# A change to a kernel

A Trainium2 kernel in Tile for eight cores. Each change is traced through the code before it is run; then its result is given, and at the end why.

## The inputs

From the reference program:

~~~python
kernel_name = 'mk_adj_resnorm_d1_adj_r2_d9d0b1'
_drawn_inputs = setup_float32
def setup_float32(seed: int=0):
    np.random.seed(seed)
    _w = jnp.asarray
    def _rec_inputs():
        import jax
        import jax.numpy as jnp
        _gk = jax.random.key(0)
        x = -0.0005207 + 1.001 * jax.random.normal(jax.random.fold_in(_gk, 1), (8192, 128), jnp.float32)
        _a = jax.random.bernoulli(jax.random.fold_in(_gk, 2), 0.000488281, (8192, 8192))
        _a = jnp.logical_or(_a, jnp.swapaxes(_a, -1, -2))
        _a = jnp.logical_or(_a, jnp.eye(8192, dtype=bool))
        _af = _a.astype(jnp.float32)
        adj = _af
        return (x, adj)
    x, adj = _rec_inputs()
    def _L0_gnn_setup():
        import jax, jax.numpy as jnp
        import numpy as np
        NEG_INF = -9000000000000000.0
        NEG_SLOPE = 0.2
        key = jax.random.key(0)
        k1, k2, k3, k4 = jax.random.split(key, 4)
        N, d_in, d_out = (4096, 128, 128)
        x = jax.random.normal(k1, (N, d_in), dtype=jnp.float32)
        adj = jax.random.randint(k2, (N, N), 0, 2).astype(jnp.float32)
        W = jax.random.normal(k3, (d_in, d_out), dtype=jnp.float32) * (1.0 / np.sqrt(d_in))
        a = jax.random.normal(k4, (2 * d_out,), dtype=jnp.float32) * (1.0 / np.sqrt(2 * d_out))
        return {'x': x, 'adj': adj, 'W': W, 'a': a}
    _L0_gnn_all = _L0_gnn_setup()
    _L0_gnn_in = {k: v for k, v in _L0_gnn_all.items() if k in ('W', 'a')}
    del _L0_gnn_all
    return {'x': x, 'adj': adj, 'L0_gnn_W': _L0_gnn_in['W'], 'L0_gnn_a': _L0_gnn_in['a']}
def setup_float32(seed=0):
    import zlib
    import numpy as np
    out = dict(_drawn_inputs(seed))
    spreads = {}
    factors = {}
    for name, (base, spread) in spreads.items():
        noise = np.random.default_rng([zlib.crc32(name.encode()), seed]).standard_normal(out[name].shape)
        drawn = base * np.exp(spread * noise) if base else spread * noise
        out[name] = jnp.asarray(drawn.astype(out[name].dtype))
    for name, factor in factors.items():
        out[name] = (out[name] * factor).astype(out[name].dtype)
    return out
def setup_inputs():
    return {k: jnp.asarray(v).astype(jnp.bfloat16) for k, v in setup_float32(0).items()}
~~~

## The kernel

This version passes the check below.

~~~python
from concourse import bass, mybir
from concourse.libnrt import PhysicalAddress, get_dma_mask_from_physical, logical_to_physical_core_id
BF = mybir.dt.bfloat16
F32 = mybir.dt.float32
Alu = mybir.AluOpType
Act = mybir.ActivationFunctionType
AX = mybir.AxisListType
ENG = mybir.EngineType
D = 128
R = 1024
RT = R // 128
U = 32
NP = 4
PC = 2
NO = RT // PC
LIM = 40.0
LOGK = -40.0
RCLAMP = 2.718281828 ** (0.8 * LIM + 0.5 + LOGK)
def input_shard_spec():
    return {"adj": (("core_a", "core_b", "hbm"), None), "x": (("core_a", "core_b", "hbm"), None)}
def kernel(tc, ins, outs):
    nc = tc.nc
    x, adj, W, a = ins["x"], ins["adj"], ins["L0_gnn_W"], ins["L0_gnn_a"]
    out = outs[0]
    SYNC = mybir.DependencyInfo(mybir.DependencyClass.Sync, mybir.DependencyReason.DATA)
    LAG = 4
    order = [(0, c) for c in range(LAG)]
    for c in range(LAG, 16):
        order += [(0, c), (1, c - LAG)]
    order += [(1, c) for c in range(16 - LAG, 16)]
    POOL_UNITS = {1, 3, 5, 7, 10, 12, 14, 17, 19, 21, 23}
    NBUF = 15
    with (
        tc.sbuf_pool(name="const", bufs=1) as cp,
        tc.sbuf_pool(name="adjp", bufs=NBUF) as ap_,
        tc.sbuf_pool(name="work", bufs=3) as wp,
        tc.psum_pool(name="psum", bufs=1) as pp,
        tc.manual_schedule(),
    ):
        def const(name, shape, dtype=F32):
            return cp.tile(shape, dtype, name=name)
        x_own = const("x_own", [128, RT, D], BF)
        w_sb = const("w_sb", [128, D], BF)
        a_sb = const("a_sb", [128, 2, D], BF)
        ident = const("ident", [128, 128], BF)
        ident_f = const("ident_f", [128, 128])
        zero = const("zero", [128, 512], BF)
        mhalf = const("mhalf", [128, PC])
        logk = const("logk", [128, 1])
        prod = const("prod", [128, 2, D])
        wa = const("wa", [128, 2])
        wa4 = const("wa4", [128, 4], BF)
        wlo = const("wlo", [128, 2])
        wsb = const("wsb", [128, 2, 128], BF)
        wmean = const("wmean", [128, 1])
        wc = const("wc", [128, D], BF)
        xT = [const(f"xT{al}", [128, 2, 64, 4], BF) for al in range(2)]
        xTn = [xT[n // 4][:].rearrange("d h q t -> d (h q t)")[:, n % 4 * 128:n % 4 * 128 + 128] for n in range(RT)]
        xTo = [xT[al][:].rearrange("d h q t -> d t (h q)") for al in range(2)]
        xw_own = [const(f"xw_own{k}", [128, 2, D], BF) for k in range(NP)]
        xw = const("xw", [128, NP, 8, 2, D], BF)
        t_own = const("t_own", [128, RT])
        c_own = const("c_own", [128, RT])
        tcol = const("tcol", [128, 8, RT])
        s_own = const("s_own", [128, RT])
        ts0 = const("ts0", [128, RT, 4])
        rb = const("rb", [128, 2, 2, 256], BF)
        b_col = const("b_col", [128, 8, RT])
        adjd = const("adjd", [128, RT], BF)
        ro = const("ro", [128, RT])
        bo = const("bo", [128, RT])
        nod = const("nod", [128, RT])
        dfix = const("dfix", [128, RT])
        dg = const("dg", [128, RT, 128], BF)
        rec = const("rec", [128, D + 1])
        every = const("every", [128, 8, RT, D], BF)
        y_all = const("y_all", [128, RT, D], BF)
        xc = const("xc", [128, RT, D])
        xs = const("xs", [128, RT])
        xm = const("xm", [128, RT])
        zs = const("zs", [128, RT, 2, 64])
        v = const("v", [128, RT, D])
        vj = const("vj", [128, PC, D], BF)
        ss = const("ss", [128, RT])
        rstd = const("rstd", [128, RT])
        rs = const("rs", [128, RT])
        nc.sync.dma_start(out=x_own[:].rearrange("p (a t) d -> p a t d", a=2), in_=x[:, :].rearrange("(a p t) d -> p a t d", a=2, t=4))
        nc.scalar.dma_start(out=w_sb[:], in_=W[:, :])
        nc.sync.dma_start(out=a_sb[:], in_=a[:].rearrange("(o k d) -> o k d", o=1, k=2).to_broadcast([128, 2, D]))
        adj_v = adj[:, :].rearrange("(a p t) (r k j) -> p a t k r j", a=2, t=4, r=8, k=NP)
        adj_t = []
        def load_adj(after=None):
            u = len(adj_t)
            at = ap_.tile([128, 4, 2, 256], BF, name="at")
            al, c = order[u]
            k, r = c // 4, c % 4 * 2
            ld = nc.sync.dma_start(out=at[:], in_=adj_v[:, al, :, k, r:r + 2, :])
            if after is not None:
                tc.add_manual_dep(ld.ins, after.ins.name, SYNC, reason="behind the exchange")
            adj_t.append(at)
        for _ in range(2):
            load_adj()
        pid = nc.sync.partition_id()
        nc.gpsimd.memset(ident[:], 1.0)
        nc.gpsimd.affine_select(out=ident[:], in_=ident[:], pattern=[[-1, 128]], compare_op=Alu.is_equal,
                                fill=0.0, base=0, channel_multiplier=1)
        nc.vector.memset(zero[:], 0.0)
        nc.vector.memset(logk[:], LOGK)
        nc.vector.memset(mhalf[:], -0.5)
        nc.vector.tensor_copy(ident_f[:], ident[:])
        zT = pp.tile([128, 2, 512], F32, name="zT")
        sc = zT[:, 0, 0:RT * 4].rearrange("p (n k) -> p n k", k=4)
        for _ in range(6):
            nc.tensor.matmul(zT[:, 1, :], zero[:, 0:128], zero[:], start=True, stop=True)
        nc.vector.tensor_tensor(prod[:], a_sb[:], w_sb[:].rearrange("p (o d) -> p o d", o=1).to_broadcast([128, 2, D]),
                                Alu.mult)
        nc.vector.tensor_reduce(out=wa[:], in_=prod[:], axis=AX.X, op=Alu.add)
        pt = pp.tile([128, 2, 8, 128], BF, name="pta", bufs=3)
        for h in range(2):
            for k in range(4):
                nc.tensor.transpose(pt[:, h, k, :], x_own[:, h * 4 + k, :], ident[:])
        nc.vector.tensor_copy(xTo[0], pt[:, 0, 0:4])
        nc.scalar.copy(xTo[1], pt[:, 1, 0:4])
        nc.vector.tensor_copy(wa4[:, 0:2], wa[:])
        nc.vector.tensor_tensor(wlo[:], wa[:], wa4[:, 0:2], Alu.subtract)
        nc.vector.tensor_copy(wa4[:, 2:4], wlo[:])
        for n in range(RT):
            nc.tensor.matmul(sc[:, n, :], xTn[n], wa4[:], start=True, stop=True)
        for k in range(2):
            nc.vector.tensor_scalar(wsb[:, k, :], zero[:, 0:128], wa4[:, 2 * k:2 * k + 1], None, Alu.add)
        nc.vector.tensor_reduce(out=wmean[:], in_=w_sb[:], axis=AX.X, op=Alu.add)
        nc.vector.tensor_copy(ts0[:], sc)
        t_inst = nc.vector.tensor_tensor(t_own[:], ts0[:, :, 1], ts0[:, :, 3], Alu.add)
        nc.vector.tensor_scalar(wmean[:], wmean[:], -1.0 / D, None, Alu.mult)
        nc.vector.tensor_scalar(wc[:], w_sb[:], wmean[:], None, Alu.add)
        nc.scalar.activation(c_own[:], t_own[:], Act.Exp, scale=0.2)
        pw = pp.tile([128, 2, 4, D], F32, name="pta", bufs=3)
        sbc = pp.tile([128, 2, 512], F32, name="pta", bufs=3)
        def mm_xw(n):
            nc.tensor.matmul(pw[:, n // 4, n % 4, :], xTn[n], wc[:], start=True, stop=True)
        mm_xw(0)
        mm_xw(1)
        for al in range(2):
            for h in range(2):
                for k in range(2):
                    nc.tensor.matmul(sbc[:, al, h * 256:(h + 1) * 256], wsb[:, k, :],
                                     xT[al][:, h].rearrange("d q t -> d t q"),
                                     start=k == 0, stop=k == 1)
        for n in range(2, RT):
            mm_xw(n)
        def evac_xw(k, engine):
            c = c_own[:, 2 * k:2 * k + 2]
            if engine is nc.vector:
                nc.vector.tensor_copy(xw_own[k][:, :, D - 1], c)
            else:
                nc.scalar.copy(xw_own[k][:, :, D - 1], c)
            for e in range(2):
                n = 2 * k + e
                src, dst = pw[:, n // 4, n % 4, 0:D - 1], xw_own[k][:, e, 0:D - 1]
                if engine is nc.vector:
                    last = nc.vector.tensor_scalar(dst, src, c[:, e:e + 1], None, Alu.mult)
                else:
                    last = nc.scalar.activation(dst, src, Act.Copy, scale=c[:, e:e + 1])
            return last
        e_inst = evac_xw(0, nc.vector)
        ccm = tc.collective(replica_groups=[list(range(8))], shared_outs=[tcol[:], xw[:], every[:]], sems=1 + NP + NO)
        cc = ccm.__enter__()
        inc = cc.remote_dma_broadcast_einops(tcol[:], t_own[:], remote_sem=cc.sems[0], repeat="R p f -> S p R f")
        def send_xw(k):
            inc = cc.remote_dma_broadcast_einops(
                xw[:, k].rearrange("p r e d -> p r (e d)"), xw_own[k][:].rearrange("p n d -> p (n d)"),
                remote_sem=cc.sems[1 + k], repeat="R p f -> S p R f")
            cc.wait_inc(cc.sems[1 + k], inc, acquire=[xw[:, k]])
        send_xw(0)
        cc.wait_inc(cc.sems[0], inc, acquire=[tcol[:]])
        for al in range(2):
            rba = rb[:, al].rearrange("p h f -> p (h f)")
            nc.scalar.activation(rba, sbc[:, al, :], Act.Exp, bias=logk[:], scale=-0.8)
            nc.vector.tensor_scalar(rba, rba, RCLAMP, None, Alu.min)
        nc.scalar.activation(b_col[:], tcol[:], Act.Exp, bias=logk[:], scale=0.8)
        evac_xw(1, nc.vector)
        evac_xw(2, nc.scalar)
        evac_xw(3, nc.scalar)
        nc.gpsimd.tensor_copy(rec[:, 0:D - 1], ident_f[:, 0:D - 1])
        nc.gpsimd.tensor_scalar(rec[:, D - 1:D], ident_f[:, D - 1:D], 1.0, None, Alu.subtract)
        nc.gpsimd.tensor_copy(rec[:, D:D + 1], ident_f[:, D - 1:D])
        jobs = [
            lambda: nc.vector.tensor_tensor(s_own[:], ts0[:, :, 0], ts0[:, :, 2], Alu.add),
            lambda: nc.scalar.activation(ro[:], s_own[:], Act.Exp, bias=logk[:], scale=-0.8),
            lambda: nc.scalar.activation(bo[:], t_own[:], Act.Exp, bias=logk[:], scale=0.8),
            lambda: nc.vector.tensor_scalar(ro[:], ro[:], RCLAMP, None, Alu.min),
            lambda: nc.vector.tensor_scalar(nod[:], adjd[:], 0.0, None, Alu.is_le),
            lambda: nc.vector.tensor_tensor(bo[:], bo[:], ro[:], Alu.max),
            lambda: nc.vector.tensor_tensor(dfix[:], bo[:], nod[:], Alu.mult),
        ]
        for n in range(RT):
            jobs.append(lambda n=n: nc.scalar.activation(dg[:, n, :], ident[:], Act.Copy, scale=dfix[:, n:n + 1]))
        for t in range(RT):
            jobs.append(lambda t=t: nc.scalar.activation(xc[:, t, :], x_own[:, t, :], Act.Copy, accum_out=xs[:, t:t + 1]))
        jobs.append(lambda: nc.scalar.mul(xm[:], xs[:], -1.0 / D))
        for t in range(RT):
            jobs.append(lambda t=t: nc.scalar.activation(xc[:, t, :], x_own[:, t, :], Act.Identity, bias=xm[:, t:t + 1]))
        pts, pTs, gts = {}, {}, {}
        def tile_of(c, e):
            return c // 4, c % 4 * 2 + e // 2, e % 2
        def stage_tr(u):
            at = adj_t[u]
            pt = pp.tile([128, 2, 4, 4, 64], BF, name="pta", bufs=3)
            for e in range(4):
                for t in range(4):
                    for h in range(2):
                        q = slice(h * 64, (h + 1) * 64)
                        nc.tensor.transpose(pt[:, h, e, t, :], at[q, t, e // 2, e % 2 * 128:e % 2 * 128 + 128], ident[q, q])
            pts[u] = pt
        def stage_g(u):
            al, c = order[u]
            if al:
                return
            gt = wp.tile([128, 2, 2, 4, 256], BF, name="gt", bufs=LAG + 2)
            for e in range(4):
                k, r, e2 = tile_of(c, e)
                n = 2 * k + e2
                nc.vector.tensor_scalar(gt[:, :, :, e, :].rearrange("p a h f -> p (a h) f"),
                                        rb[:].rearrange("p a h f -> p (a h) f"), b_col[:, r, n:n + 1], None, Alu.max)
            gts[c] = gt
        def stage_ew(u):
            al, c = order[u]
            pT = wp.tile([128, 2, 4, 256], BF, name="pT", bufs=7)
            g = gts[c][:, al].rearrange("p h e r -> p (h e r)")
            f = lambda ap: ap.rearrange("p h e r -> p (h e r)")
            pin = pts[u][:].rearrange("p h e t q -> p (h e t q)")
            if u in POOL_UNITS:
                av = wp.tile([128, 2048], BF, name="av", bufs=2)
                nc.scalar.activation(av[:], pin, Act.Sign)
                last = nc.gpsimd.tensor_tensor(f(pT[:]), av[:], g, Alu.mult)
            else:
                last = nc.vector.tensor_tensor(f(pT[:]), pin, g, Alu.min)
            pTs[u] = pT
            return last
        done = [0, 0]
        def stage_mm(u):
            al, c = order[u]
            for e in range(4):
                k, r, e2 = tile_of(c, e)
                nc.tensor.matmul(zT[:, al, :], xw[:, k, r, e2, :], pTs[u][:, :, e, :],
                                 start=(not done[al] and e == 0), stop=(done[al] == 15 and e == 3))
            done[al] += 1
            if done[al] == 12:
                for n in range(4 * al, 4 * al + 4):
                    h, q0 = n % 4 // 2, n % 2 * 32
                    z = zT[:, al, h * 256:(h + 1) * 256].rearrange("d (t q) -> d t q", q=64)
                    nc.tensor.matmul(
                        z[:, :, q0:q0 + 32], xw_own[n // 2][:, n % 2, :], dg[:, n, :].rearrange("k (q t) -> k t q", t=4),
                        start=False, stop=False, skip_group_check=True)
        out_v = out[:, :].rearrange("(r a p t) d -> p a r t d", r=8, a=2, t=4)
        def evac_z(al):
            t4 = slice(al * 4, al * 4 + 4)
            zv = zT[:, al, :].rearrange("p (h t q) -> p h t q", h=2, q=64)
            nc.scalar.copy(zs[:, t4, 0, :], zv[:, 0])
            nc.vector.tensor_copy(zs[:, t4, 1, :], zv[:, 1])
        def residual(c):
            ph = pp.tile([128, PC, 512], F32, name="pta", bufs=3)
            for k in range(PC):
                t = c * PC + k
                nc.tensor.matmul(ph[:, k, 0:D + 1], zs[:, t, :, :].rearrange("p h q -> p (h q)"), rec[:], start=True, stop=True)
            nc.vector.reciprocal(rs[:, c * PC:(c + 1) * PC], ph[:, :, D])
            for k in range(PC):
                t = c * PC + k
                nc.vector.scalar_tensor_tensor(v[:, t, :], ph[:, k, 0:D], rs[:, t:t + 1], xc[:, t, :], Alu.mult, Alu.add)
                nc.scalar.activation(vj[:, k, :], v[:, t, :], Act.Square, accum_out=ss[:, t:t + 1])
        def scale(c):
            ts_ = slice(c * PC, (c + 1) * PC)
            nc.gpsimd.tensor_scalar(rstd[:, ts_], ss[:, ts_], 1.0 / D, 1e-5, Alu.mult, Alu.add)
            nc.gpsimd.tensor_tensor(rstd[:, ts_], rstd[:, ts_], mhalf[:], Alu.pow)
        def finish(c):
            for k in range(PC):
                t = c * PC + k
                nc.vector.tensor_scalar(y_all[:, t, :], v[:, t, :], rstd[:, t:t + 1], None, Alu.mult)
        def to_rank0(cs):
            for arm in tc.SwitchCoreId([ENG.Pool, ENG.SP]):
                rank = arm.logical % 8
                first = arm.logical - rank
                node = arm.node_id_4
                dst = logical_to_physical_core_id(first, node)
                for c in cs:
                    ts_ = slice(c * PC, (c + 1) * PC)
                    al, t0 = c * PC // 4, c * PC % 4
                    sem = cc.sems[1 + NP + c]
                    if rank:
                        pa = PhysicalAddress.from_phys(dst, node_id=node)
                        cc.remote_dma(every[:, rank, ts_, :], y_all[:, ts_, :], remote_sem=sem, pid=pa.pnc, routing_id=pa.rid,
                                      dma_engine_mask=get_dma_mask_from_physical(int(arm) % 128, dst))
                    else:
                        inc = sum(bin(get_dma_mask_from_physical(logical_to_physical_core_id(first + r, node), dst)).count("1")
                                  for r in range(1, 8))
                        cc.wait_inc(sem, inc, acquire=[every[:, 1:8, ts_, :]])
                        nc.sync.dma_start(out=out_v[:, al, 0, t0:t0 + PC, :], in_=y_all[:, ts_, :])
                        nc.sync.dma_start(out=out_v[:, al, 1:8, t0:t0 + PC, :], in_=every[:, 1:8, ts_, :])
        load_adj(after=t_inst)
        nc.sync.dma_start(
            out=adjd[:], in_=adj[:, :].flatten()[bass.ds(pid * R, R, 8 * R + 1)].rearrange("(n p) -> p n", n=RT))
        for _ in range(2):
            load_adj()
        pieces = {3: 1, 7: 2, 12: 3}
        half = [lambda: (evac_z(0), residual(0), scale(0)), lambda: (residual(1), scale(1), finish(0)),
                lambda: (finish(1), to_rank0([0, 1]))]
        sched, evs = {}, {}
        for u in range(U):
            sched.setdefault(u // 2 + (3 if u in POOL_UNITS else 1), []).append(u)
        for b in range(U // 2 + 3):
            us = [u for u in (2 * b, 2 * b + 1) if u < U]
            for u in us:
                stage_tr(u)
            for u in sorted(us, key=lambda u: u not in POOL_UNITS) if b else []:
                stage_g(u)
            for u in sorted(us, key=lambda u: u not in POOL_UNITS) if b else us:
                if b == 0:
                    stage_g(u)
                evs[u] = stage_ew(u)
                if u in pieces:
                    send_xw(pieces[u])
                    load_adj(after=evs[u - 2])
            while len(adj_t) < min(U, [8, 8, 14, 14, 14, 20, 20][b] if b < 7 else U, 2 * b + 2 + NBUF):
                load_adj()
            if b >= 2:
                for _ in range(min(3, len(jobs))):
                    jobs.pop(0)()
            for u in sched.get(b, []):
                stage_mm(u)
            if done[0] == 16 and half:
                half.pop(0)()
        evac_z(1)
        residual(2)
        residual(3)
        scale(2)
        scale(3)
        finish(2)
        to_rank0([2])
        finish(3)
        to_rank0([3])
        ccm.__exit__(None, None, None)
~~~

## The check

Each version is built for the chip and then run in the instruction-level simulator with its race detector on. The run must end, and the outputs must be finite and agree with the reference within bounds. A version can fail by a data race, a semaphore race, a deadlock, NaN or inf, wrong values, a read of memory that it has not written, or a refusal by the build. The simulator fills memory that was never written with NaN and refuses most reads of bytes that still belong to an earlier tile. Tile gives a tile its slot at its first write; tiles of one tag take their slots in the order in which the code first writes them, while other ready work may be reordered; a deadlock over slots is found when the kernel is built.

## Change 1, to the kernel above

~~~diff
--- before.py
+++ after.py
@@ -28,8 +28,8 @@
     for c in range(LAG, 16):
         order += [(0, c), (1, c - LAG)]
     order += [(1, c) for c in range(16 - LAG, 16)]
-    POOL_UNITS = {1, 3, 5, 7, 10, 12, 14, 17, 19, 21, 23}
-    NBUF = 15
+    POOL_UNITS = {0, 3, 5, 7, 10, 12, 14, 17, 19, 21, 23}
+    NBUF = 14
     with (
         tc.sbuf_pool(name="const", bufs=1) as cp,
         tc.sbuf_pool(name="adjp", bufs=NBUF) as ap_,
@@ -66,6 +66,7 @@
         ts0 = const("ts0", [128, RT, 4])
         rb = const("rb", [128, 2, 2, 256], BF)
         b_col = const("b_col", [128, 8, RT])
+        nb_col = const("nb_col", [128, 8, RT])
         adjd = const("adjd", [128, RT], BF)
         ro = const("ro", [128, RT])
         bo = const("bo", [128, RT])
@@ -136,17 +137,17 @@
         nc.scalar.activation(c_own[:], t_own[:], Act.Exp, scale=0.2)
         pw = pp.tile([128, 2, 4, D], F32, name="pta", bufs=3)
         sbc = pp.tile([128, 2, 512], F32, name="pta", bufs=3)
+        def pw_of(n):
+            return zT[:, 1, n * 128:(n + 1) * 128] if n < 2 else pw[:, n // 4, n % 4, :]
         def mm_xw(n):
-            nc.tensor.matmul(pw[:, n // 4, n % 4, :], xTn[n], wc[:], start=True, stop=True)
-        mm_xw(0)
-        mm_xw(1)
+            nc.tensor.matmul(pw_of(n), xTn[n], wc[:], start=True, stop=True)
         for al in range(2):
             for h in range(2):
                 for k in range(2):
                     nc.tensor.matmul(sbc[:, al, h * 256:(h + 1) * 256], wsb[:, k, :],
                                      xT[al][:, h].rearrange("d q t -> d t q"),
                                      start=k == 0, stop=k == 1)
-        for n in range(2, RT):
+        for n in range(RT):
             mm_xw(n)
         def evac_xw(k, engine):
             c = c_own[:, 2 * k:2 * k + 2]
@@ -156,7 +157,7 @@
                 nc.scalar.copy(xw_own[k][:, :, D - 1], c)
             for e in range(2):
                 n = 2 * k + e
-                src, dst = pw[:, n // 4, n % 4, 0:D - 1], xw_own[k][:, e, 0:D - 1]
+                src, dst = pw_of(n)[:, 0:D - 1], xw_own[k][:, e, 0:D - 1]
                 if engine is nc.vector:
                     last = nc.vector.tensor_scalar(dst, src, c[:, e:e + 1], None, Alu.mult)
                 else:
@@ -177,10 +178,11 @@
             rba = rb[:, al].rearrange("p h f -> p (h f)")
             nc.scalar.activation(rba, sbc[:, al, :], Act.Exp, bias=logk[:], scale=-0.8)
             nc.vector.tensor_scalar(rba, rba, RCLAMP, None, Alu.min)
+        evac_xw(1, nc.vector)
+        evac_xw(2, nc.vector)
+        evac_xw(3, nc.vector)
         nc.scalar.activation(b_col[:], tcol[:], Act.Exp, bias=logk[:], scale=0.8)
-        evac_xw(1, nc.vector)
-        evac_xw(2, nc.scalar)
-        evac_xw(3, nc.scalar)
+        nc.scalar.activation(nb_col[:], b_col[:], Act.Copy, scale=-1.0)
         nc.gpsimd.tensor_copy(rec[:, 0:D - 1], ident_f[:, 0:D - 1])
         nc.gpsimd.tensor_scalar(rec[:, D - 1:D], ident_f[:, D - 1:D], 1.0, None, Alu.subtract)
         nc.gpsimd.tensor_copy(rec[:, D:D + 1], ident_f[:, D - 1:D])
@@ -217,12 +219,20 @@
             if al:
                 return
             gt = wp.tile([128, 2, 2, 4, 256], BF, name="gt", bufs=LAG + 2)
+            gts[c] = gt
             for e in range(4):
                 k, r, e2 = tile_of(c, e)
                 n = 2 * k + e2
+                if c < LAG:
+                    nc.vector.tensor_scalar(gt[:, 0, :, e, :], rb[:, 0], b_col[:, r, n:n + 1], None, Alu.max)
+                    gjobs.append((c, lambda r=r, n=n: dif.append(wp.tile([128, 2, 256], F32, name="dif", bufs=2)) or
+                                 nc.scalar.activation(dif[-1][:], rb[:, 1], Act.Relu, bias=nb_col[:, r, n:n + 1])))
+                    gjobs.append((c, lambda r=r, n=n, e=e: nc.scalar.activation(
+                        gt[:, 1, :, e, :], dif[-1][:], Act.Identity, bias=b_col[:, r, n:n + 1])))
+                    continue
                 nc.vector.tensor_scalar(gt[:, :, :, e, :].rearrange("p a h f -> p (a h) f"),
                                         rb[:].rearrange("p a h f -> p (a h) f"), b_col[:, r, n:n + 1], None, Alu.max)
-            gts[c] = gt
+        gjobs, dif = [], []
         def stage_ew(u):
             al, c = order[u]
             pT = wp.tile([128, 2, 4, 256], BF, name="pT", bufs=7)
@@ -297,10 +307,10 @@
                         nc.sync.dma_start(out=out_v[:, al, 0, t0:t0 + PC, :], in_=y_all[:, ts_, :])
                         nc.sync.dma_start(out=out_v[:, al, 1:8, t0:t0 + PC, :], in_=every[:, 1:8, ts_, :])
         load_adj(after=t_inst)
+        load_adj(after=e_inst)
         nc.sync.dma_start(
             out=adjd[:], in_=adj[:, :].flatten()[bass.ds(pid * R, R, 8 * R + 1)].rearrange("(n p) -> p n", n=RT))
-        for _ in range(2):
-            load_adj()
+        load_adj()
         pieces = {3: 1, 7: 2, 12: 3}
         half = [lambda: (evac_z(0), residual(0), scale(0)), lambda: (residual(1), scale(1), finish(0)),
                 lambda: (finish(1), to_rank0([0, 1]))]
@@ -322,7 +332,11 @@
                     load_adj(after=evs[u - 2])
             while len(adj_t) < min(U, [8, 8, 14, 14, 14, 20, 20][b] if b < 7 else U, 2 * b + 2 + NBUF):
                 load_adj()
-            if b >= 2:
+            gjobs.sort(key=lambda job: job[0])
+            for _ in range(5 if b < 2 else 8):
+                if gjobs:
+                    gjobs.pop(0)[1]()
+            if b >= 3:
                 for _ in range(min(3, len(jobs))):
                     jobs.pop(0)()
             for u in sched.get(b, []):
~~~

### Trace

1. Hunks in order.
   - `POOL_UNITS` swaps 1 for 0, and `NBUF` goes 15 to 14 (tag `at`).
   - New const `nb_col`, [128,8,8] F32.
   - `pw_of` sends xw tiles 0 and 1 to `zT[:, 1, 0:256]`. The `mm_xw` calls all come after the `sbc` matmuls, and `evac_xw` reads through `pw_of`.
   - `evac_xw(2)` and `(3)` move to VectorE, the `b_col` Exp goes after them, and `nb_col` is added.
   - For c < 4, `stage_g` writes only `gt[:, 0]` on VectorE and queues the `gt[:, 1]` work as `gjobs`, with new tag `dif` (2 slots).
   - One load now waits on `e_inst`. The loop drains `gjobs`, and `jobs` starts at b = 3.

2. Space, since one pool shrinks and another grows. `at` is 4*2*256*2 = 4096 B, so adjp is 14*4096 = 57344. Work holds gt 6*8192 = 49152, pT 7*4096 = 28672, av 2*4096 = 8192 and dif 2*2048 = 4096, together 90112. The const tiles without `nb_col` add to 63804 (xw and every 16384 each, xc, zs and v 4096 each, the rest small), and rounding to 32 B adds about 196. With `nb_col` at 256, the sum is 63804 + 196 + 256 + 57344 + 90112 = 211712. The Trainium skill's SBUF page gives about 208 KiB usable, 212992 B. The margin is about 1,200 B, and the net growth is only 256 B. It fits on the printed tiles.

3. PSUM: do tiles 0 and 1 in `zT` bank 1 clash with anything? Writers of that bank are the six warm-up matmuls (earlier, PE order), then `mm_xw(0)` to columns 0:128 and `mm_xw(1)` to 128:256, both `start=True, stop=True`. By the Trainium skill's PSUM page a start matmul clears written bits over the bank and leaves data, so tile 0's values survive `mm_xw(1)`, and neither group accumulates afterwards. `sc` lies in bank 0. The reader is `evac_xw(0, nc.vector)`, in the code before any `stage_mm`. The next writer is the first al = 1 `stage_mm`, at b = 5; the same tile `zT` carries that write-after-read dependency. That matmul has `start=(not done[al] and e == 0)` over all 512 columns. No stale sum remains.

4. `pta` slots. First writes are now pt, sbc, pw, then `stage_tr(0)`, (1), (2). Those three need the copies of pt, the two Exps of `sbc`, and `evac_xw(1..3)` on VectorE. All are issued before the loop and depend on no adjacency unit. Columns `pw[:, 0, 0:2]` are never written; `pw_of` reads pw only for n >= 2, so none of those bytes is read. No cycle here.

5. VectorE order: `rba` min, then three evacs, then the loop. The evacs wait for `c_own` and PE only. `send_xw(1)` at u = 3 follows `evac_xw(1)`; pieces 2 and 3 follow likewise. `nb_col` reads `b_col` one line after its Exp, and that Exp still follows the wait acquiring `tcol`. Same-engine dependencies through tiles on VectorE and ScalarE are semaphored.

6. Are the halves `gt[:, 1]` written before `stage_ew` reads them? From `order`, (1,0) is u = 5, (1,1) u = 7, (1,2) u = 9, (1,3) u = 11. Each c makes 8 jobs.
   - b = 0: 16 queued (c = 0, 1), 5 popped.
   - b = 1: sorted order is 3 then 2, so c = 3 is queued before c = 2; the stable sort by c repairs that. 5 popped, total 10.
   - b = 2: `stage_ew(5)` needs 8, has 10. Pops to 18.
   - b = 3: `stage_ew(7)` needs 16, has 18. Pops to 26.
   - b = 4: `stage_ew(9)` needs 24, has 26. Pops to 32.
   - b = 5: `stage_ew(11)` needs 32, has 32.

   Every write precedes its read in the code, so the reads get true dependencies.

7. Could `dif[-1]` name the wrong tile? Five pops at b = 0 end after the Relu of c = 0, e = 2. Its Identity is the first remaining c = 0 job, and the stable sort leaves it first. At b = 1 it runs before any new append. Totals 10, 18, 26, 32 are even afterwards, so pairs stay whole. `append` returns None, so `or` evaluates the activation. Loop variables r, n, e are bound as defaults. The third `dif` needs the first released by its Identity, earlier on the same ScalarE queue.

8. Values and operands: Relu(rb - b) in F32, then + b, equals max(rb, b), rounded once to bf16. The difference is F32, so rounding stays far below bf16. Shapes are [128,2,256] throughout; biases are F32 [128,1]. ScalarE reads and writes SBUF here, which is legal, and Relu is in every table set.

9. `gt` has 6 slots. The seventh, c = 6 at u = 8 (b = 4), needs `gts[0]` free; its last reader is `stage_ew(5)` on Pool at b = 2, and the ScalarE writers popped by b = 1. That wait only looks backwards.

10. `pT` with unit 0 on Pool: `sched` puts u = 0 at block 3, u = 1 at block 1. First writes go 0,1,3,2,5,4,7, then 6. At u = 6 the tiles of 1 and 2 have been consumed (blocks 1 and 2), so free slots exist. Were the slot of 0 demanded instead, `stage_mm(0)` needs only transposes 6 and 7 ahead of it on PE; transpose 7 waits on `stage_ew(4)` or `stage_ew(5)`, not 6. No loop either way. Later live counts: six in b = 4 and six in b = 5. The first `stage_mm` of al = 0 is now u = 1, and the start flag follows `done`, not u. Units 1 (min) and 0 (Sign, mult) give the same product for 0/1 adjacency, since g stays far below 1.

11. `at` with 14 slots: loads are 5 before the loop, 8 at b = 0, 9 from the piece at u = 3, 14 at b = 2, 15 from u = 7 (needs transpose 0, done), 20 at b = 5, 21 at u = 12. At b = 7 the bound is 30; load 29 needs transpose 15, issued in b = 7. At b = 8, 32. `evs[u - 2]` is evs[1], evs[5], evs[10], all present. `load_adj(after=e_inst)` waits for VectorE work that needs no adjacency, so SP cannot hang on it.

12. Delayed `jobs`: 32 in number, three per block from b = 3. The 15 through `dg` end in b = 7. The twelfth al = 0 `stage_mm` falls at b = 10, counting Pool units at u//2 + 3. The `xc` jobs end in b = 13; `residual(0)` comes at b = 14, where u = 26 brings `done[0]` to 16. Both consumers follow.

13. Weighing: no fault was met. The riskiest new access is the read of `gts[c][:, 1]` by `stage_ew(11)`, closed by `range(5 if b < 2 else 8)` giving exactly 32 pops by the end of b = 4. The leftover doubt is the tight margin of about 1,200 B of SBUF, where reservations not printed could matter. The version is expected to pass.

Verdict before the run: it passes the check (chance of passing: 88 in 100).

### Result

The version passed the check.

## Why change 1 passed

A near version read memory that it had not written, or went out of bounds:

~~~text
concourse.bass_interp.WorkerFailure: Worker process crashed during simulation: 1 (exit code 1), 2 (exit code 1), 3 (exit code 1), 4 (exit code 1), 5 (exit code 1), 6 (exit code 1), 7 (exit code 1), 8 (exit code 1)
Worker 1 raised RuntimeError: Attempt to read data for sbuf tensor gt_430 (id: 71) accessed memory that's partially uninitialized
(The other workers' errors are in this exception's `raised`, and on stderr.)
~~~

From that version to this one:

~~~diff
--- before.py
+++ after.py
@@ -226,8 +226,8 @@
                 if c < LAG:
                     nc.vector.tensor_scalar(gt[:, 0, :, e, :], rb[:, 0], b_col[:, r, n:n + 1], None, Alu.max)
-                    gjobs.append(lambda r=r, n=n: dif.append(wp.tile([128, 2, 256], F32, name="dif", bufs=2)) or
-                                 nc.scalar.activation(dif[-1][:], rb[:, 1], Act.Relu, bias=nb_col[:, r, n:n + 1]))
-                    gjobs.append(lambda r=r, n=n, e=e: nc.scalar.activation(
-                        gt[:, 1, :, e, :], dif[-1][:], Act.Identity, bias=b_col[:, r, n:n + 1]))
+                    gjobs.append((c, lambda r=r, n=n: dif.append(wp.tile([128, 2, 256], F32, name="dif", bufs=2)) or
+                                 nc.scalar.activation(dif[-1][:], rb[:, 1], Act.Relu, bias=nb_col[:, r, n:n + 1])))
+                    gjobs.append((c, lambda r=r, n=n, e=e: nc.scalar.activation(
+                        gt[:, 1, :, e, :], dif[-1][:], Act.Identity, bias=b_col[:, r, n:n + 1])))
                     continue
                 nc.vector.tensor_scalar(gt[:, :, :, e, :].rearrange("p a h f -> p (a h) f"),
@@ -333,7 +333,8 @@
             while len(adj_t) < min(U, [8, 8, 14, 14, 14, 20, 20][b] if b < 7 else U, 2 * b + 2 + NBUF):
                 load_adj()
+            gjobs.sort(key=lambda job: job[0])
             for _ in range(5 if b < 2 else 8):
                 if gjobs:
-                    gjobs.pop(0)()
+                    gjobs.pop(0)[1]()
             if b >= 3:
                 for _ in range(min(3, len(jobs))):
~~~

It holds because every `gt[:, 1]` half of c < 4 is written, in code order, before the `stage_ew` that reads it. The tile that the sort decides is c = 2; by the pop count alone c = 3 is the closest.

At b = 1 unit 3 is in `POOL_UNITS`, so `stage_g(3)` queues its eight jobs ahead of those of `stage_g(2)`. Pops total 5, 10, 18, 26 and 32 after b = 0 to 4. Unit 9, `(1, 2)`, reads `gts[2][:, 1]` in b = 4, before that block's pops, when 26 have run. `gjobs.sort(key=lambda job: job[0])` makes those 26 all of c = 0, 1 and 2, plus two of c = 3, whose remaining six run at the end of b = 4, before unit 11.

The near version popped the unsorted list. Its 26 were c = 0, 1 and 3, plus only the Relu and Identity of c = 2, e = 0. `gt[:, 1, :, 1:4, :]` was unwritten when unit 9 read it. That matches the message that `gt_430` was "partially uninitialized"; the message prints no unit, but by the count c = 2 is the only tile that is read with a part unwritten.

The deciding rule comes from the code and the message: a dependency orders a read only after writes already traced, so a later job cannot fill an earlier read.

On a chip. No chip run of this version is shown, and a pass in the simulator leaves that open.

The trace in hindsight. Step 6 decided it: it found that 3 is queued before 2, credited the stable sort, and counted 10, 18, 26 and 32 pops against needs of 8, 16, 24 and 32. Those recount correctly. Step 13 named the read by unit 11, "closed by" the pop count; that is true, with no job to spare, but the near run broke, by the count, at c = 2, which unit 9 reads, where the sort is what holds. The build and run settle the doubt over the margin of about 1,200 B of SBUF in step 2, and the slot questions of steps 4, 9, 10 and 11.

To carry over. When a change defers part of a tile's writes to a job queue drained by a fixed count per block, list the queue in its real append order and check, at each reader, that the jobs already popped include that tile's.
